# A change to a kernel

A Trainium2 kernel in raw Bass. Each change is traced through the code before it is run; then its result is given, and at the end why.

## The inputs

From the reference program:

~~~python
kernel_name = 'mk_adj_resnorm_d2_adj_r2_2f5a1f'
_drawn_inputs = setup_inputs
def setup_inputs(seed: int=0):
    np.random.seed(seed)
    _w = jnp.asarray
    def _rec_inputs():
        import jax
        import jax.numpy as jnp
        _gk = jax.random.key(seed)
        x = -9.806e-05 + 1 * jax.random.normal(jax.random.fold_in(_gk, 1), (4096, 64), jnp.float32)
        _a = jax.random.bernoulli(jax.random.fold_in(_gk, 2), 0.000488281, (4096, 4096))
        _a = jnp.logical_or(_a, jnp.swapaxes(_a, -1, -2))
        _a = jnp.logical_or(_a, jnp.eye(4096, dtype=bool))
        adj = _a.astype(jnp.int32)
        return (x, adj)
    x, adj = _rec_inputs()
    def _L0_gnn_setup():
        import jax, jax.numpy as jnp
        import numpy as np
        N = 4096
        D = 64
        NEG_INF = -9000000000000000.0
        LEAKY_SLOPE = 0.01
        key = jax.random.key(seed)
        k1, k2, k3 = jax.random.split(key, 3)
        h = jax.random.normal(k1, (N, D), dtype=jnp.float32)
        adj = jax.random.randint(k2, (N, N), 0, 2, dtype=jnp.int32)
        bound = float(np.sqrt(6.0 / (2 * D + 1)))
        a = jax.random.uniform(k3, (2 * D, 1), dtype=jnp.float32, minval=-bound, maxval=bound)
        return {'h': h, 'adj': adj, 'a': a}
    _L0_gnn_all = _L0_gnn_setup()
    _L0_gnn_in = {k: v for k, v in _L0_gnn_all.items() if k in ('a',)}
    del _L0_gnn_all
    def _L1_gnn_setup():
        import jax, jax.numpy as jnp
        import numpy as np
        ALPHA = 0.2
        NEG_INF = -9000000000000000.0
        key = jax.random.key(seed)
        k1, k2, k3, k4 = jax.random.split(key, 4)
        N, F_IN, F_OUT = (512, 64, 64)
        h = jax.random.normal(k1, (N, F_IN), dtype=jnp.float32)
        adj = jax.random.randint(k2, (N, N), 0, 2, dtype=jnp.int32)
        lim_W = 1.414 * np.sqrt(6.0 / (F_IN + F_OUT))
        W = jax.random.uniform(k3, (F_IN, F_OUT), minval=-lim_W, maxval=lim_W, dtype=jnp.float32)
        lim_a = 1.414 * np.sqrt(6.0 / (2 * F_OUT + 1))
        a = jax.random.uniform(k4, (2 * F_OUT, 1), minval=-lim_a, maxval=lim_a, dtype=jnp.float32)
        return {'h': h, 'adj': adj, 'W': W, 'a': a}
    _L1_gnn_all = _L1_gnn_setup()
    _L1_gnn_in = {k: v for k, v in _L1_gnn_all.items() if k in ('W', 'a')}
    del _L1_gnn_all
    return {'x': x, 'adj': adj, 'L0_gnn_a': _L0_gnn_in['a'], 'L1_gnn_W': _L1_gnn_in['W'], 'L1_gnn_a': _L1_gnn_in['a']}
def setup_inputs(seed=0):
    import zlib
    import numpy as np
    out = dict(_drawn_inputs(seed))
    spreads = {}
    factors = {}
    for name, (base, spread) in spreads.items():
        noise = np.random.default_rng([zlib.crc32(name.encode()), seed]).standard_normal(out[name].shape)
        drawn = base * np.exp(spread * noise) if base else spread * noise
        out[name] = jnp.asarray(drawn.astype(out[name].dtype))
    for name, factor in factors.items():
        out[name] = (out[name] * factor).astype(out[name].dtype)
    return out
~~~

## The kernel

This version passes the check below. Parts that the changes do not touch are left out, as marked.

~~~python
from contextlib import ExitStack
import concourse.bass as bass
from concourse import mybir
P = 128
N = 4096
F = 64
NQ = 8
TI = 4
KB = 8
NB = 4
ROWS = TI * P
KP = 2
NU = KB // KP
UW = KP * P
LEAD = 2
FD = F + 1
PD = F + 2
SPLIT = 3
WC = SPLIT * FD
SR = 4
# ... lines 21 to 25 left out
WORD = 0xFFFFFFFF
# ... lines 27 to 35 stand in the diff
F32 = mybir.dt.float32
# ... lines 37 to 43 left out
def fast_attention(nc, x, adj, a0, w1, a1, x1_dram, out, flag, stored):
    with ExitStack() as ctx:
        def sb(name, shape, dt):
            return ctx.enter_context(nc.sbuf_tensor(name, shape, dt))
        def ps(name, shape, dt):
            return ctx.enter_context(nc.psum_tensor(name, shape, dt))
        def sem(name):
            return ctx.enter_context(nc.semaphore(name))
        mask_t = sb("mask_t", [P, NQ, KB, TI, P], U32)
        enc = sb("enc", [P, NU, TI, UW], F32)
        odd = sb("odd", [P, KP * TI * P], U32)
# ... lines 55 to 62 stand in the diff
        xout = sb("xout", [P, TI, F], F32)
        ident = sb("ident", [P, P], F32)
        ones = sb("ones", [P, 1], F32)
        share = sb("share", [P, 1], F32)
        att1 = sb("att1", [F, 2], F32)
        proj = sb("proj", [P, 2, PD], F32)
        dcol = sb("dcol", [P, 2, KB * NB], F32)
        scol = sb("scol", [P, 2, NQ, TI], F32)
        scur = sb("scur", [P, TI], F32)
        dcen = sb("dcen", [P, KB * NB], F32)
        scen = sb("scen", [P, 2, NQ * TI], F32)
        bcol = sb("bcol", [P, 2, KB * NB], F32)
        acol = sb("acol", [P, 2, 2, NQ, TI], F32)
# ... lines 76 to 80 left out
        cmax = sb("cmax", [P, 2, 2], F32)
        meanv = sb("meanv", [P, F], F32)
        small = sb("small", [P, 6, TI], F32)
        bst = sb("bst", [P, TI, 6], F32)
        mv = sb("mv", [P, TI, 2], F32)
# ... lines 86 to 92 left out
        s_prod, d_prod, x_chunks = spare(NQ - 1, 1), spare(NQ - 2, 0), spare(NQ - 2, 1)
        acc = [ps(f"acc{t}", [P, 512], F32) for t in range(TI)]
        tb = ps("tb", [P, TI, P], F32)
        pg = ps("pg", [P, 512], F32)
        srcb = ps("srcb", [P, 2, 512], F32)
        x_landed = [sem(f"x_landed{i}") for i in range(2)]
# ... lines 99 to 113 left out
        s_first = sem("s_first")
        d_mult = sem("d_mult")
        s_set = sem("s_set")
        d_set = sem("d_set")
        looked = sem("looked")
        turned = sem("turned")
        masked = sem("masked")
        rows_turned = sem("rows_turned")
        xt_set = sem("xt_set")
        projected = sem("projected")
        grp_set = sem("grp_set")
# ... lines 125 to 130 left out
        cmax_set = sem("cmax_set")
        dcen_set = sem("dcen_set")
        b_set = sem("b_set")
        scen_set = sem("scen_set")
        a_set = sem("a_set")
        w_prod = sem("w_prod")
        w_vec = sem("w_vec")
        w_act = sem("w_act")
        limits = sem("limits")
# ... lines 140 to 145 stand in the diff
        negs = sem("negs")
# ... lines 147 to 150 left out
        pdone = [sem(f"pdone{i}") for i in range(2)]
        recips = sem("recips")
# ... lines 153 to 159 stand in the diff
        rstd_end = sem("rstd_end")
        out_end = sem("out_end")
        adj_v = adj.rearrange("(q p t) (u j) -> q u p t j", t=TI, p=P, u=NU)
        x_v = x.rearrange("(h q p t) d -> h p q (t d)", h=2, t=TI, p=P)
# ... lines 164 to 171 stand in the diff
        pos16 = pos[:, :, :, :].rearrange("p r i b -> p r (i b)").bitcast(U16)
        neg8 = neg[:, :, :, :].bitcast(FP8)
        pos8 = pos[:, :, :, :].bitcast(FP8)
        part = scr[:, 0, :].rearrange("p (t s c) -> p t s c", t=TI, s=2)
        num = scr[:, 1, 0:TI * FD].rearrange("p (t c) -> p t c", t=TI)
        tmp = scr[:, 1, TI * FD:2 * TI * FD].rearrange("p (t c) -> p t c", t=TI)
        zero_row, den, rden, var, rstd, mhalf = (small[:, i, :] for i in range(6))
        def wide(col, c):
            return col.unsqueeze(2).broadcast_to([P, TI, c])
        def later(count):
            return not isinstance(count, int) or count > 0
        def apart(eng, count):
            if not isinstance(count, int):
                eng.nop(nofuse=True)
        def is_first(q):
# ... lines 187 to 192 stand in the diff
            for layer in range(2):
                body(layer, 0)
                body(layer, 1)
                with eng.Fori(0, (NQ - 4) // 2) as i:
                    body(layer, 2 * i + 2)
# ... lines 198 to 203 stand in the diff
            return q + (k + steps) // KB, (k + steps) % KB
        def before(layer, q):
            if is_first(q):
                return None if layer == 0 else (0, NQ - 1, NQ - 1)
            return layer, q - 1, NQ * layer + q - 1
        def multiply(eng, ops, layer, g):
            n = NQ * layer + g
            cs = slice(NB * g, NB * g + NB)
            if layer == 1:
# ... lines 213 to 229 stand in the diff
                .then_inc(done, 1)
            eng.wait_ge(done, base + 2)
            ops.tensor_tensor(num, num, tmp, ALU.add).then_inc(done, 1)
        def epilogue_empty_rows(eng, ops, layer, q, Q):
# ... lines 234 to 269 left out
        def epilogue_norm(eng, ops, layer, q, Q):
            done, end = pdone[layer], EPI[layer] * (q + 1)
            numf = num[:, :, 0:F]
            eng.wait_ge(bn_done, TI * (Q + 1))
            apart(eng, q)
            ops.tensor_scalar(var, mv[:, :, 1], EPS, None, ALU.add).then_inc(done, 1)
            eng.wait_ge(done, end - 3)
            if ops is nc.gpsimd:
                ops.tensor_tensor(rstd, var, mhalf, ALU.pow).then_inc(done, 1)
            ops.tensor_tensor(numf, numf, wide(mv[:, :, 0], F), ALU.subtract).then_inc(done, 1)
        def epilogue_end(eng, ops, layer, q, Q):
            done, end = pdone[layer], EPI[layer] * (q + 1)
            numf = num[:, :, 0:F]
            eng.wait_ge(done, end - 1)
            if later(Q):
                eng.wait_ge(stored, 16 * Q)
            if layer == 1:
                eng.wait_ge(rows_turned, NQ)
            elif later(q):
                eng.wait_ge(rows_turned, q)
            ops.tensor_tensor(xout[:, :, :], numf, wide(rstd, F), ALU.mult).then_inc(done, 1)
# ... lines 291 to 308 left out
            def body(layer, q):
                if before(layer, q) is not None:
                    store(*before(layer, q)[0:2])
                if layer == 1:
                    load_resid(q)
# ... lines 314 to 317 left out
        def _(pool):
# ... lines 319 to 337 left out
            pool.wait_ge(x_landed[1], 16)
# ... lines 339 to 341 left out
            pool.wait_ge(ones_col, 1)
# ... lines 343 to 349 stand in the diff
                stages = {0: epilogue_sums, 1: epilogue_empty_rows, 2: epilogue_divide, 4: epilogue_norm,
                          5: epilogue_end}
                loads = {0: (0,), 2: (1,), 4: (2,), 6: (3,)} if layer == 0 and not (is_first(q) or is_last(q)) else {}
# ... lines 353 to 360 stand in the diff
                    for g in groups.get(k, ()):
# ... lines 362 to 370 stand in the diff
        def _(act):
            for h in range(2):
                act.dma_start(x_chunks[:, h * half:(h + 1) * half].rearrange("p (k b) d -> p k (b d)", b=NB), x_v[h])\
                    .then_inc(x_landed[h], 16)
            act.wait_ge(x_landed[0], 16)
            nc.scalar.copy(val[:, 0:half, 0:F], x_chunks[:, 0:half]).then_inc(val_set, 1)
            act.wait_ge(x_landed[1], 16)
            nc.scalar.copy(val[:, half:, 0:F], x_chunks[:, half:]).then_inc(val_set, 1)
            act.wait_ge(wt_turned, 1)
            nc.scalar.copy(wt[:, :], tb[0:F, 0, :]).then_inc(wt_copied, 1)
            def exps_of_d(layer, c0, c1, n):
                act.wait_ge(dcen_set, n + 1)
# ... lines 383 to 398 stand in the diff
            def compare(layer, q, k):
                Q = NQ * layer + q
# ... lines 401 to 410 left out
                for b in range(NB):
                    c = NB * k + b
                    ins = nc.scalar.activation(neg[:, k % SR, :, b], srcb[:, q % 2, :], ACT.Sign,
                                               bias=dcol[:, layer, c:c + 1])
                ins.then_inc(signs, 1)
            def body(layer, q):
# ... lines 417 to 432 stand in the diff
                        if k >= 5:
                            keep_parts(1, k - 5)
# ... lines 435 to 449 stand in the diff
        def _(dve):
            def look(n):
                dve.wait_ge(masked, KP * (n + 1))
                dve.wait_ge(looked, n + 1)
                nc.vector.scalar_tensor_tensor(odd[:, :], mask_pairs[:, n, :], NOT_BINARY, odd[:, :],
                                               ALU.bitwise_and, ALU.bitwise_or).then_inc(looked, 1)
# ... lines 456 to 464 left out
            def spread_max(layer):
                dve.wait_ge(stat_turned, layer + 1)
                nc.vector.tensor_reduce(gst[0:1, 0:1], pg[0:1, 0:P], AX.X, ALU.max).then_inc(gst_set, 1)
            def centre(layer, c0, c1):
                dve.wait_ge(cmax_set, layer + 1)
                nc.vector.tensor_scalar(dcen[:, c0:c1], dcol[:, layer, c0:c1], cmax[:, layer, 0:1], ABOVE,
                                        ALU.subtract, ALU.min).then_inc(dcen_set, 1)
# ... lines 472 to 504 stand in the diff
                    .then_inc(negs, 1)
            def positive(layer, q, k):
                u = KB * (NQ * layer + q) + k
                bits = mask_t[:, q, k, :, :].rearrange("p t i -> p (t i)").bitcast(U16)
                if later(u - MR + 1):
                    dve.wait_ge(mm_done, u - MR + 1)
                dve.wait_ge(negs, u + 1)
                nc.vector.tensor_tensor(pos16[:, k % MR, :], neg16[:, k % SR, :], bits, ALU.bitwise_xor)\
                    .then_inc(poss, 1)
# ... lines 514 to 527 left out
            def take_reciprocal(layer, q):
                dve.wait_ge(pdone[layer], EPI[layer] * q + 5)
                nc.vector.reciprocal(rden, den).then_inc(recips, 1)
            def take_stats(layer, q, Q):
                dve.wait_ge(pdone[layer], EPI[layer] * (q + 1) - 4)
                for t in range(TI):
                    nc.vector.bn_stats(bst[:, t, :], num[:, t, 0:F]).then_inc(bn_part, 1)
                dve.wait_ge(bn_part, TI * (Q + 1))
                apart(dve, q)
                for t in range(TI):
# ... lines 538 to 546 stand in the diff
                v = pg[:, 0:TI * PD].rearrange("p (b c) -> p b c", c=PD)
                vv = val[:, :, :].rearrange("p (g b) c -> p g b c", b=NB)
                dd = dcol[:, 1, :].rearrange("p (g b) -> p g b", b=NB)
                nc.vector.tensor_copy(vv[:, g, :, 0:F], v[:, :, 0:F]).then_inc(grp_set, 1)
                nc.vector.tensor_copy(dd[:, g, :], v[:, :, F]).then_inc(grp_set, 1)
                nc.vector.tensor_copy(scol[:, 1, g, :], v[:, :, F + 1]).then_inc(grp_set, 1)
# ... lines 553 to 568 left out
            def set_flag():
                dve.wait_ge(ok_turned, 1)
                nc.vector.tensor_reduce(ok[0:1, 1:2], pg[0:1, P:2 * P], AX.X, ALU.min).then_inc(ok_set, 1)
                dve.wait_ge(ok_set, 3)
# ... lines 573 to 579 stand in the diff
                return nc.vector.tensor_tensor(out[:, c0:c1], x_chunks[:, c0:c1], over_rows(att0[:, which, :], c1 - c0),
                                               ALU.mult)
            dve.wait_ge(a_landed, 16)
            dve.wait_ge(x_landed[0], 16)
            times(0, half, 1, d_prod).then_inc(d_mult, 1)
            times(0, TI, 0, s_prod).then_inc(s_first, 1)
# ... lines 586 to 606 left out
            centre(0, 0, KB * NB)
# ... lines 608 to 633 stand in the diff
                        extract(*ahead(layer, q, k, 1))
                    if done is not None and k == 0:
                        sum_parts(*done)
# ... lines 637 to 658 stand in the diff
                    if layer == 1 and is_second(q) and k == 0:
                        take_mean(1)
# ... lines 661 to 675 stand in the diff
                        elif layer == 0:
# ... lines 677 to 681 left out
                    if layer == 0 and is_last(q):
# ... lines 683 to 689 left out
                        if k in (3, 4):
# ... lines 691 to 711 stand in the diff
                        dve.wait_ge(mm_done, KB * (Q + 1))
# ... lines 713 to 765 stand in the diff
        def _(pe):
# ... lines 767 to 792 left out
            def turn_group(g):
# ... lines 794 to 799 stand in the diff
                for h in range(TI // 2):
                    ins = nc.tensor.transpose(pg[:, h * P:(h + 1) * P],
                                              xout[:, 2 * h:2 * h + 2, :].rearrange("p t d -> p (t d)"), ident[:, :])
                ins.then_inc(rows_turned, 1)
# ... lines 804 to 809 left out
            def products(layer, q, k, between):
                Q = NQ * layer + q
# ... lines 812 to 817 left out
                for t in range(TI):
# ... lines 819 to 823 left out
                    for b in range(NB):
                        c = NB * k + b
                        for side, m in enumerate((pos8[:, k % MR], neg8[:, k % SR])):
                            first = k == 0 and b == 0 and side == 0
                            last = k == KB - 1 and b == NB - 1 and side == 1
                            ins = nc.tensor.matmul(
                                acc[t][:, side * WC:(side + 1) * WC], m[:, t * P:(t + 1) * P, b],
                                wmov[:, c, side * WC:(side + 1) * WC], start=first, stop=last, skip_group_check=True)
# ... lines 832 to 842 stand in the diff
            nc.tensor.transpose(tb[0:F, 0, :], wl1[:, :], ident[:, :]).then_inc(wt_turned, 1)
# ... lines 844 to 851 left out
            def body(layer, q):
                Q = NQ * layer + q
                done = before(layer, q)
                for k in range(KB):
# ... lines 856 to 887 stand in the diff
                            spread_rows(NQ, 0)
                    products(layer, q, k, between)
            all_supertiles(pe, body)
def general_attention(nc, x, adj, a0, w1, a1, out):
# ... lines 892 to 895 left out
    with ExitStack() as ctx:
        def sb(name, shape, dt):
            return ctx.enter_context(nc.sbuf_tensor(name, shape, dt))
        def sem(name):
            return ctx.enter_context(nc.semaphore(name))
# ... lines 901 to 905 left out
        mhalf = sb("g_mhalf", [P, 1], F32)
# ... lines 907 to 923 left out
        mv = sb("g_mv", [P, 2], F32)
        var = sb("g_var", [P, 1], F32)
        rstd = sb("g_rstd", [P, 1], F32)
        spread_ps = ctx.enter_context(nc.psum_tensor("g_spread_ps", [P, TI, P], F32))
        turn_ps = ctx.enter_context(nc.psum_tensor("g_turn_ps", [P, 2, TI, P], F32))
        sum_ps = ctx.enter_context(nc.psum_tensor("g_sum_ps", [P, F], F32))
# ... lines 930 to 944 left out
        steps = sem("g_steps")
# ... lines 946 to 958 left out
        def apart(eng, count):
            if not isinstance(count, int):
                eng.nop(nofuse=True)
# ... lines 962 to 1173 left out
~~~

## The check

Each version is built for the chip and then run in the instruction-level simulator with its race detector on. The run must end, and the outputs must be finite and agree with the reference within bounds. A version can fail by a data race, a semaphore race, a deadlock, NaN or inf, wrong values, a read of memory that it has not written, or a refusal by the build. The simulator fills memory that was never written with NaN and refuses most reads of bytes that still belong to an earlier tile. The race detector takes semaphore waits and drains, with what follows from them, as order. Queue order serves between TensorE's matmuls and transposes, except in the row-tile case below; on another engine it does not order a compute instruction's write after an earlier compute instruction's read, whatever the distance. It also counts as data races, when nothing orders them, two engines on one PSUM bank and 32-partition quadrant, reads included; two matmuls from different row tiles of one tiling mode into one bank and quadrant; and two Pool instructions in which different Q7 cores both read or both write the same 16 partitions, the cores being counted from each operand's start partition. A wait on an engine's compute instruction covers its earlier compute instructions. Most reads of SBUF or PSUM bytes last written under another tensor's name are refused, padding included.

## Change 1, to the kernel above

~~~diff
--- before.py
+++ after.py
@@ -27,9 +27,11 @@
 NOT_BINARY = 0xC7C7C7C7
 EPI = (13, 17)
 EARLY = 6
-LOOK = (1, 2, 4, 5)
-LATE = NU * (NQ - 2)
+LOOKS = {2: (5, 6), NQ - 2: (4, 5, 6)}
+LATE_LOOKS = {1: (2, 4, 6), NQ - 1: (1, 2, 3)}
+LATE = 11
 WEIGH = 2
+MEAN_STEPS = (1, 2, 4, 5)
 ALU = mybir.AluOpType
 ACT = mybir.ActivationFunctionType
 AX = mybir.AxisListType
@@ -55,8 +57,9 @@
         neg = sb("neg", [P, SR, ROWS, NB], I8)
         pos = sb("pos", [P, MR, ROWS, NB], I8)
         wmov = sb("wmov", [P, KB * NB, 2 * WC], BF16)
+        vsum = sb("vsum", [P, 2, F], F32)
         val = sb("val", [P, KB * NB, FD], F32)
-        split = sb("split", [P, 1, NB, 2, 2, FD], F32)
+        split = sb("split", [P, NB, 2, 2, FD], F32)
         xt = sb("xt", [P, TI // 2, P], F32)
         scr = sb("scr", [P, 2, 2 * TI * FD], F32)
         resid = sb("resid", [P, TI, F], F32)
@@ -140,6 +143,7 @@
         ok_set = sem("ok_set")
         ok_turned = sem("ok_turned")
         flag_set = sem("flag_set")
+        val_summed = sem("val_summed")
         mean_ps = sem("mean_ps")
         mean_set = sem("mean_set")
         signs = sem("signs")
@@ -153,7 +157,9 @@
         bn_part = sem("bn_part")
         bn_done = sem("bn_done")
         elu_exp = sem("elu_exp")
-        tile_end = sem("tile_end")
+        tile_summed = sem("tile_summed")
+        side_scaled = sem("side_scaled")
+        tile_added = sem("tile_added")
         rows_end = sem("rows_end")
         low_end = sem("low_end")
         var_end = sem("var_end")
@@ -164,8 +170,15 @@
         x1_v = x1_dram.rearrange("(q p t) d -> q p (t d)", t=TI, p=P)
         out_v = out.rearrange("(q p t) d -> q p (t d)", t=TI, p=P)
         half = NQ * TI // 2
-        top = split[:, :, :, :, :, :].rearrange("p n b s r c -> p (n b s r c)").bitcast(BF16)\
-            .rearrange("p (n b s r c h) -> p n b s r c h", n=1, b=NB, s=2, r=2, h=2)[:, :, :, :, :, :, 1]
+        lots = NB * 2 * 2 * FD
+        other_split = [flat[:, 0:lots].rearrange("p (b s r c) -> p b s r c", b=NB, s=2, r=2) for flat in (
+            mask_t[:, NQ - 3].rearrange("p k t i -> p (k t i)").bitcast(F32),
+            enc[:, 1:3].rearrange("p u t j -> p (u t j)"))]
+        def parts_of(layer, g):
+            return split[:, :, :, :, :] if g % 2 == 0 else other_split[layer]
+        def top_of(layer, g):
+            return parts_of(layer, g).rearrange("p b s r c -> p (b s r c)").bitcast(BF16)\
+                .rearrange("p (b s r c h) -> p b s r c h", b=NB, s=2, r=2, h=2)[:, :, :, :, :, 1]
         enc8 = enc[:, :, :, :].bitcast(FP8)
         mask_pairs = mask_t[:, :, :, :, :].rearrange("p q (u k) t i -> p (q u) (k t i)", u=NU)
         neg16 = neg[:, :, :, :].rearrange("p r i b -> p r (i b)").bitcast(U16)
@@ -187,6 +200,8 @@
             return isinstance(q, int) and q == 0
         def is_second(q):
             return isinstance(q, int) and q == 1
+        def is_last_but_one(q):
+            return isinstance(q, int) and q == NQ - 2
         def is_last(q):
             return isinstance(q, int) and q == NQ - 1
         def all_supertiles(eng, body):
@@ -198,6 +213,8 @@
                     body(layer, 2 * i + 3)
                 body(layer, NQ - 2)
                 body(layer, NQ - 1)
+        def s_lots(layer, q):
+            return 6 if layer else 2 if q < 2 else 4
         def ahead(layer, q, k, steps):
             if layer == 1 or is_last(q) and k + steps >= KB:
                 return None
@@ -213,17 +230,18 @@
                 eng.wait_ge(grp_set, 3 * (g + 1))
                 eng.wait_ge(b_set, 4 if g < EARLY else 2 * (g - EARLY) + 6)
                 eng.wait_ge(mm_done, KB * (NQ - 1) + g + 1)
-            if later(n):
-                eng.wait_ge(w_vec, WEIGH * n)
-                eng.wait_ge(w_act, n)
-            ops.tensor_tensor(split[:, 0, :, :, 0, :], val[:, cs, :].unsqueeze(2).broadcast_to([P, NB, 2, FD]),
+                eng.wait_ge(turned, KB * (NQ - 1) + 6 if g % 2 else 1)
+            if n > 1:
+                eng.wait_ge(w_vec, WEIGH * (n - 1))
+                eng.wait_ge(w_act, n - 1)
+            ops.tensor_tensor(parts_of(layer, g)[:, :, :, 0, :], val[:, cs, :].unsqueeze(2).broadcast_to([P, NB, 2, FD]),
                               bcol[:, :, cs].rearrange("p s b -> p b s").unsqueeze(3).broadcast_to([P, NB, 2, FD]),
                               ALU.mult).then_inc(w_prod, 1)
         def epilogue_sums(eng, ops, layer, q, Q):
             done, base = pdone[layer], EPI[layer] * q
             numf, tmpf = num[:, :, 0:F], tmp[:, :, 0:F]
             eng.wait_ge(acc_free, TI * (Q + 1))
-            eng.wait_ge(a_set, 2 * (layer + 1))
+            eng.wait_ge(a_set, s_lots(layer, q))
             ops.tensor_tensor(num, part[:, :, 0, :], wide(acol[:, layer, 0, q, :], FD), ALU.mult)\
                 .then_inc(done, 1)
             ops.tensor_tensor(tmp, part[:, :, 1, :], wide(acol[:, layer, 1, q, :], FD), ALU.mult)\
@@ -343,7 +361,7 @@
             pool.wait_ge(b_set, 2)
             for g in range(KB):
                 multiply(pool, nc.gpsimd, 0, g)
-                if g % KP == 0:
+                if g % KP == 1:
                     load_adj(1, g // KP)
             def body(layer, q):
                 done = before(layer, q)
@@ -353,8 +371,6 @@
                 groups = {}
                 if layer == 0 and is_last(q):
                     groups = {6: (2, 3, 4)}
-                if layer == 1 and is_first(q):
-                    groups = {}
                 for k in range(KB):
                     for u in loads.get(k, ()):
                         load_adj(q + 1, u)
@@ -362,9 +378,32 @@
                         multiply(pool, nc.gpsimd, 1, g)
                     if done is not None and k in stages:
                         stages[k](pool, nc.gpsimd, *done)
+                    if layer == 0 and k == 3 and q >= 2:
+                        add_values(q - 2)
+            def change_layers():
+                multiply(pool, nc.gpsimd, 1, 5)
+                add_values(NQ - 2)
+                multiply(pool, nc.gpsimd, 1, 6)
+                pool.wait_ge(pdone[0], EPI[0] * NQ - 3)
+                nc.gpsimd.tensor_tensor(rstd, var, mhalf, ALU.pow).then_inc(pdone[0], 1)
+                multiply(pool, nc.gpsimd, 1, 7)
+                add_values(NQ - 1)
+            def add_values(g):
+                pool.wait_ge(grp_set, 3 * g + 1)
+                v = val[:, NB * g:NB * g + NB, 0:F]
+                if g == 0:
+                    nc.gpsimd.tensor_tensor(vsum[:, :, :], v[:, 0:2], v[:, 2:4], ALU.add).then_inc(val_summed, 1)
+                else:
+                    for h in range(2):
+                        pool.wait_ge(val_summed, 2 * g - 1 + h)
+                        nc.gpsimd.tensor_tensor(vsum[:, :, :], vsum[:, :, :], v[:, 2 * h:2 * h + 2], ALU.add)\
+                            .then_inc(val_summed, 1)
             for layer in range(2):
                 for q in range(NQ):
-                    body(layer, q)
+                    if layer == 1 and is_first(q):
+                        change_layers()
+                    else:
+                        body(layer, q)
             pool.wait_ge(var_end, 1)
             nc.gpsimd.tensor_tensor(rstd, var, mhalf, ALU.pow).then_inc(rstd_end, 1)
         @block.scalar
@@ -383,16 +422,31 @@
                 nc.scalar.activation(bcol[:, 0, c0:c1], dcen[:, c0:c1], ACT.Exp).then_inc(b_set, 1)
                 nc.scalar.activation(bcol[:, 1, c0:c1], dcen[:, c0:c1], ACT.Exp, scale=SLOPE[layer])\
                     .then_inc(b_set, 1)
-            def exps_of_s(layer):
-                act.wait_ge(scen_set, 2 * (layer + 1))
+            def exps_of_s(layer, q0, q1):
+                act.wait_ge(scen_set, s_lots(layer, q0))
                 for side, scale in ((0, 1 - SLOPE[layer]), (1, SLOPE[layer] - 1)):
-                    nc.scalar.activation(acol[:, layer, side, :, :].rearrange("p q t -> p (q t)"),
-                                         scen[:, side, :], ACT.Exp, scale=scale).then_inc(a_set, 1)
+                    nc.scalar.activation(acol[:, layer, side, q0:q1, :].rearrange("p q t -> p (q t)"),
+                                         scen[:, side, TI * q0:TI * q1], ACT.Exp, scale=scale).then_inc(a_set, 1)
             def keep_parts(layer, g):
                 n = NQ * layer + g
                 w = wmov[:, NB * g:NB * g + NB].rearrange("p b (s c) -> p b s c", s=2)[:, :, :, 0:2 * FD]
                 act.wait_ge(w_vec, WEIGH * n + 1)
-                nc.scalar.copy(w, top[:, 0].rearrange("p b s r c -> p b s (r c)")).then_inc(w_act, 1)
+                nc.scalar.copy(w, top_of(layer, g).rearrange("p b s r c -> p b s (r c)")).then_inc(w_act, 1)
+            def copy_turned(g):
+                act.wait_ge(rows_turned, g + 1)
+                if later(g):
+                    act.wait_ge(projected, g)
+                apart(act, g)
+                nc.scalar.copy(xt[:, :, :], pg[:, 0:TI * F].rearrange("p (h i) -> p h i", i=P)).then_inc(xt_set, 1)
+            def group_values(g):
+                act.wait_ge(projected, g + 1)
+                apart(act, g)
+                v = pg[:, 0:TI * PD].rearrange("p (b c) -> p b c", c=PD)
+                vv = val[:, :, :].rearrange("p (g b) c -> p g b c", b=NB)
+                dd = dcol[:, 1, :].rearrange("p (g b) -> p g b", b=NB)
+                nc.scalar.copy(vv[:, g, :, 0:F], v[:, :, 0:F]).then_inc(grp_set, 1)
+                nc.scalar.copy(dd[:, g, :], v[:, :, F]).then_inc(grp_set, 1)
+                nc.scalar.copy(scol[:, 1, g, :], v[:, :, F + 1]).then_inc(grp_set, 1)
             def elu(q):
                 act.wait_ge(pdone[1], EPI[1] * q + 9)
                 nc.scalar.activation(tmp[:, :, 0:F], tmp[:, :, 0:F], ACT.Exp).then_inc(elu_exp, 1)
@@ -417,16 +471,19 @@
                 done = before(layer, q)
                 for k in range(KB):
                     if layer == 1 and is_first(q) and k == KB - 1:
-                        compare(1, 1, 0)
                         exps_of_d(1, NB * (EARLY + 1), NB * KB, 3)
-                    if not (layer == 1 and is_second(q) and k == 0):
-                        compare(layer, q, k)
+                    compare(layer, q, k)
                     if layer == 0 and is_first(q):
                         if k == 0:
                             exps_of_d(0, 0, KB * NB, 0)
-                        keep_parts(0, k)
-                        if k == 3:
-                            exps_of_s(0)
+                        else:
+                            keep_parts(0, k - 1)
+                        if k == KB - 1:
+                            keep_parts(0, k)
+                        if k == 6:
+                            exps_of_s(0, 0, 2)
+                    if layer == 0 and is_second(q) and k == KB - 1:
+                        exps_of_s(0, 2, NQ)
                     if layer == 0 and is_last(q):
                         if k == 2:
                             exps_of_d(1, 0, NB * EARLY, 1)
@@ -435,15 +492,22 @@
                     if layer == 1 and is_first(q):
                         if k == 1:
                             exps_of_d(1, NB * EARLY, NB * (EARLY + 1), 2)
-                        if k < 4:
-                            keep_parts(1, k + 3)
-                        if k == 7:
-                            keep_parts(1, 7)
+                        if k in (0, 1, 4, 5, 7):
+                            keep_parts(1, {0: 3, 1: 4, 4: 5, 5: 6, 7: 7}[k])
                     if layer == 1 and is_second(q) and k == 1:
-                        exps_of_s(1)
+                        exps_of_s(1, 0, NQ)
+                    if layer == 0 and done is not None and k == 0 and not is_second(q):
+                        group_values(q - 2)
+                    if layer == 0 and done is not None and k == KB - 1 and not is_last(q):
+                        copy_turned(done[1])
                     if done is not None and done[0] == 1 and k == 5:
                         elu(done[1])
             all_supertiles(act, body)
+            act.wait_ge(pdone[1], EPI[1] * (NQ - 1))
+            for t in range(TI):
+                act.wait_ge(tile_summed, t + 1)
+                nc.scalar.activation(num[:, t, :], part[:, t, 0, :], ACT.Copy, scale=acol[:, 1, 0, NQ - 1, t:t + 1])\
+                    .then_inc(side_scaled, 1)
             act.wait_ge(low_end, 1)
             nc.scalar.activation(tmp[:, :, 0:F], tmp[:, :, 0:F], ACT.Exp).then_inc(elu_exp, 1)
         @block.vector
@@ -472,33 +536,36 @@
             def take_max(layer):
                 dve.wait_ge(max_spread, layer + 1)
                 nc.vector.tensor_copy(cmax[:, layer, 0:1], pg[:, P:P + 1]).then_inc(cmax_set, 1)
-            def clip_s(layer):
-                flat = scol[:, layer, :, :].rearrange("p q t -> p (q t)")
-                nc.vector.tensor_scalar(scen[:, 0, :], flat, cmax[:, layer, 0:1], 0.0, ALU.add, ALU.min)\
+            def clip_s(layer, q0, q1):
+                flat, cs = scol[:, layer, q0:q1, :].rearrange("p q t -> p (q t)"), slice(TI * q0, TI * q1)
+                nc.vector.tensor_scalar(scen[:, 0, cs], flat, cmax[:, layer, 0:1], 0.0, ALU.add, ALU.min)\
                     .then_inc(scen_set, 1)
-                nc.vector.tensor_scalar(scen[:, 1, :], flat, cmax[:, layer, 0:1], 0.0, ALU.add, ALU.max)\
+                nc.vector.tensor_scalar(scen[:, 1, cs], flat, cmax[:, layer, 0:1], 0.0, ALU.add, ALU.max)\
                     .then_inc(scen_set, 1)
+            def sum_s(q0, q1, products, sums):
+                dve.wait_ge(s_first, products)
+                nc.vector.tensor_reduce(scol[:, 0, q0:q1, :].rearrange("p q t -> p (q t)"), s_prod[:, TI * q0:TI * q1],
+                                        AX.X, ALU.add).then_inc(s_set, 1)
+                dve.wait_ge(s_set, sums)
             def set_scur(Q, layer, q):
                 if later(Q):
                     dve.wait_ge(spread, Q)
                 nc.vector.tensor_copy(scur[:, :], scol[:, layer, q, :]).then_inc(scur_set, 1)
             def weigh(layer, g):
                 n = NQ * layer + g
-                rest = split[:, 0, :, :, 1, :]
+                both, top = parts_of(layer, g), top_of(layer, g)
+                rest = both[:, :, :, 1, :]
                 w = wmov[:, NB * g:NB * g + NB].rearrange("p b (s r c) -> p b s r c", s=2, r=SPLIT)
                 dve.wait_ge(w_prod, n + 1)
-                nc.vector.tensor_tensor(rest, split[:, 0, :, :, 0, :], top[:, 0, :, :, 0, :], ALU.subtract)\
+                nc.vector.tensor_tensor(rest, both[:, :, :, 0, :], top[:, :, :, 0, :], ALU.subtract)\
                     .then_inc(w_vec, 1)
                 dve.wait_ge(w_vec, WEIGH * n + 1)
-                nc.vector.tensor_tensor(w[:, :, :, 2, :], rest, top[:, 0, :, :, 1, :], ALU.subtract)\
+                nc.vector.tensor_tensor(w[:, :, :, 2, :], rest, top[:, :, :, 1, :], ALU.subtract)\
                     .then_inc(w_vec, 1)
             def negative(layer, q, k):
                 u = KB * (NQ * layer + q) + k
                 bits = mask_t[:, q, k, :, :].rearrange("p t i -> p (t i)").bitcast(U16)
-                if layer == 1 and is_first(q) and k == KB - 1:
-                    dve.wait_ge(signs, u + 2)
-                else:
-                    dve.wait_ge(signs, u + 1)
+                dve.wait_ge(signs, u + 1)
                 if layer == 0:
                     dve.wait_ge(masked, u + 1)
                 nc.vector.tensor_tensor(neg16[:, k % SR, :], neg16[:, k % SR, :], bits, ALU.bitwise_and)\
@@ -538,9 +605,7 @@
                     nc.vector.bn_aggr(mv[:, t, :], bst[:, t, :]).then_inc(bn_done, 1)
             def copy_turned(g):
                 dve.wait_ge(rows_turned, g + 1)
-                if later(g):
-                    dve.wait_ge(projected, g)
-                apart(dve, g)
+                dve.wait_ge(projected, g)
                 nc.vector.tensor_copy(xt[:, :, :], pg[:, 0:TI * F].rearrange("p (h i) -> p h i", i=P)).then_inc(xt_set, 1)
             def group_values(g):
                 dve.wait_ge(projected, g + 1)
@@ -573,7 +638,7 @@
                 nc.vector.tensor_scalar(flag[0:1, 0:1], ok[0:1, 1:2], 0.5, None, ALU.is_lt).then_inc(flag_set, 1)
             def take_mean(layer):
                 dve.wait_ge(mean_ps, layer + 1)
-                shares = srcb[:, 1, :] if layer == 0 else pg[:, :]
+                shares = pg[:, :] if layer == 0 else pg[:, 0:2 * F]
                 nc.vector.tensor_reduce(meanv[:, :], shares.rearrange("p (c f) -> p f c", f=F), AX.X, ALU.add)\
                     .then_inc(mean_set, 1)
             def times(c0, c1, which, out):
@@ -608,26 +673,48 @@
             times(TI, half, 0, s_prod).then_inc(s_first, 1)
             extract(0, 0)
             weigh(0, 0)
+            def change_layers():
+                done = before(1, 0)
+                for k in range(KB):
+                    if k == 6:
+                        group_values(NQ - 1)
+                        dve.wait_ge(grp_set, 3 * NQ)
+                        centre(1, NB * (EARLY + 1), NB * KB)
+                        clip_s(1, 0, NQ)
+                    if k == 7:
+                        weigh(1, 7)
+                    negative(1, 0, k)
+                    positive(1, 0, k)
+                    if k == 0:
+                        sum_parts(*done)
+                    if k == 1:
+                        epilogue_sums(dve, nc.vector, *done)
+                    if k == 2:
+                        epilogue_empty_rows(dve, nc.vector, *done)
+                        take_reciprocal(*done[0:2])
+                        set_scur(NQ + 1, 1, 1)
+                    if k == 3:
+                        epilogue_divide(dve, nc.vector, *done)
+                        take_stats(*done)
+                        epilogue_norm(dve, nc.vector, *done)
+                    if k == 4:
+                        epilogue_end(dve, nc.vector, *done)
+                        weigh(1, 5)
+                    if k == 5:
+                        copy_turned(NQ - 1)
+                        weigh(1, 6)
             def body(layer, q):
+                if layer == 1 and is_first(q):
+                    change_layers()
+                    return
                 Q = NQ * layer + q
                 done = before(layer, q)
                 for k in range(KB):
-                    if layer == 1 and is_first(q):
-                        if k == 6:
-                            copy_turned(NQ - 1)
-                        if k == 7:
-                            group_values(NQ - 1)
-                            dve.wait_ge(grp_set, 3 * NQ)
-                            centre(1, NB * (EARLY + 1), NB * KB)
-                            clip_s(1)
                     if done is not None and done[0] == 1:
                         if k == 3:
                             take_reciprocal(*done[0:2])
                         if k == 7:
                             take_stats(*done)
-                    if layer == 1 and is_first(q) and k == 7:
-                        multiply(dve, nc.vector, 1, 7)
-                        weigh(1, 7)
                     negative(layer, q, k)
                     positive(layer, q, k)
                     if ahead(layer, q, k, 1):
@@ -637,22 +724,23 @@
                     if layer == 0 and is_first(q) and k < KB - 1:
                         weigh(0, k + 1)
                     if done is not None and done[0] == 0:
-                        if k == 2 + layer:
+                        if k == 2:
                             take_reciprocal(*done[0:2])
-                        if k == 3 + layer:
+                        if k == 3:
                             take_stats(*done)
-                        if layer == 0 and k == 6:
+                        if layer == 0 and is_last(q) and k == 6:
                             copy_turned(done[1])
-                        if layer == 0 and k == 7:
+                        if layer == 0 and is_last(q) and k == 7:
                             group_values(done[1])
-                    if layer == 0 and k in LOOK and not is_first(q) and not is_last(q):
-                        look(NU * (q - 1) + LOOK.index(k))
+                    if layer == 0 and not (is_first(q) or is_second(q) or is_last(q)):
+                        steps = LOOKS[NQ - 2 if is_last_but_one(q) else 2]
+                        if k in steps:
+                            look(2 * q - 4 + steps.index(k))
                     if layer == 1 and not is_first(q):
-                        if k == LOOK[0]:
-                            look(q + (LATE - 1))
-                        if is_last(q) and k == LOOK[1]:
-                            look(NU * NQ - 1)
-                        if is_last(q) and k == LOOK[2]:
+                        steps = LATE_LOOKS[NQ - 1 if is_last(q) else 1]
+                        if k in steps:
+                            look(3 * q + (LATE - 3 + steps.index(k)))
+                        if is_last(q) and k == 4:
                             judge()
                         if is_last(q) and k == KB - 1:
                             set_flag()
@@ -661,15 +749,21 @@
                     if layer == 1 and is_second(q) and k == 1:
                         find_limits(1)
                     if layer == 0 and is_first(q):
-                        if k == 0:
+                        if k == 1:
+                            sum_s(1, 2, 2, 2)
+                        if k == 4:
+                            clip_s(0, 0, 2)
+                        if k == 6:
+                            take_mean(0)
+                    if layer == 0 and is_second(q):
+                        if k == 1:
+                            sum_s(2, 4, 2, 3)
+                        if k == 4:
                             times(half, NQ * TI, 0, s_prod).then_inc(s_first, 1)
-                        if k == 2:
-                            take_mean(0)
-                            dve.wait_ge(s_first, 3)
-                            nc.vector.tensor_reduce(scol[:, 0, 1:, :].rearrange("p q t -> p (q t)"), s_prod[:, TI:],
-                                                    AX.X, ALU.add).then_inc(s_set, 1)
-                            dve.wait_ge(s_set, 2)
-                            clip_s(0)
+                        if k == 5:
+                            sum_s(4, NQ, 3, 4)
+                        if k == 6:
+                            clip_s(0, 2, NQ)
                     if k == 2:
                         if not is_last(q):
                             set_scur(Q + 1, layer, q + 1)
@@ -691,21 +785,15 @@
                             multiply(dve, nc.vector, 1, k - 3)
                         if k >= 3:
                             weigh(1, k - 3)
-                    if layer == 1 and is_first(q):
-                        if k == 0:
+                        if k == KB - 1:
                             dve.wait_ge(grp_set, 3 * (NQ - 1))
                             centre(1, NB * EARLY, NB * (EARLY + 1))
-                            multiply(dve, nc.vector, 1, 5)
-                            weigh(1, 5)
-                        if k == 1:
-                            multiply(dve, nc.vector, 1, 6)
-                            weigh(1, 6)
             def finish():
                 q, Q = NQ - 1, 2 * NQ - 1
                 numf, tmpf = num[:, :, 0:F], tmp[:, :, 0:F]
                 dve.wait_ge(pdone[1], EPI[1] * q)
-                dve.wait_ge(a_set, 4)
-                for t in range(TI):
+                dve.wait_ge(a_set, s_lots(1, q))
+                def sum_tile(t):
                     if t < TI - 1:
                         dve.wait_ge(acc_ready, (TI - 1) * Q + t + 1)
                     else:
@@ -713,53 +801,51 @@
                     nc.vector.tensor_reduce(
                         part[:, t, :, :],
                         acc[t][:, 0:2 * WC].rearrange("p (s r c) -> p s c r", s=2, r=SPLIT),
-                        AX.X, ALU.add).then_inc(tile_end, 1)
-                    dve.wait_ge(tile_end, 3 * t + 1)
-                    nc.vector.tensor_scalar(num[:, t, :], part[:, t, 0, :], acol[:, 1, 0, q, t:t + 1], None, ALU.mult)\
-                        .then_inc(tile_end, 1)
-                    dve.wait_ge(tile_end, 3 * t + 2)
+                        AX.X, ALU.add).then_inc(tile_summed, 1)
+                def add_sides(t):
+                    dve.wait_ge(side_scaled, t + 1)
                     nc.vector.scalar_tensor_tensor(num[:, t, :], part[:, t, 1, :], acol[:, 1, 1, q, t:t + 1],
-                                                   num[:, t, :], ALU.mult, ALU.add).then_inc(tile_end, 1)
-                dve.wait_ge(tile_end, 3 * TI)
+                                                   num[:, t, :], ALU.mult, ALU.add).then_inc(tile_added, 1)
+                sum_tile(0)
+                for t in range(1, TI):
+                    sum_tile(t)
+                    add_sides(t - 1)
+                add_sides(TI - 1)
+                dve.wait_ge(tile_added, TI)
                 nc.vector.tensor_scalar(zero_row, num[:, :, F], LEAST, None, ALU.is_lt).then_inc(rows_end, 1)
                 dve.wait_ge(rows_end, 1)
                 nc.vector.tensor_tensor(den, num[:, :, F], zero_row, ALU.add).then_inc(rows_end, 1)
-                for t in range(TI):
-                    ins = nc.vector.scalar_tensor_tensor(num[:, t, 0:F], meanv[:, :], zero_row[:, t:t + 1],
-                                                         num[:, t, 0:F], ALU.mult, ALU.add)
-                ins.then_inc(rows_end, 1)
+                nc.vector.tensor_tensor(tmpf, wide(zero_row, F), meanv[:, :].unsqueeze(1).broadcast_to([P, TI, F]), ALU.mult)\
+                    .then_inc(rows_end, 1)
                 dve.wait_ge(rows_end, 2)
                 nc.vector.reciprocal(rden, den).then_inc(recips, 1)
+                dve.wait_ge(rows_end, 3)
+                nc.vector.tensor_tensor(numf, numf, tmpf, ALU.add).then_inc(rows_end, 1)
                 dve.wait_ge(recips, 2 * NQ)
-                dve.wait_ge(rows_end, 3)
-                for t in range(TI):
-                    ins = nc.vector.tensor_scalar(tmp[:, t, 0:F], num[:, t, 0:F], rden[:, t:t + 1], 0.0, ALU.mult, ALU.min)
-                ins.then_inc(low_end, 1)
+                dve.wait_ge(rows_end, 4)
+                nc.vector.tensor_tensor(numf, numf, wide(rden, F), ALU.mult).then_inc(rows_end, 1)
+                dve.wait_ge(rows_end, 5)
+                nc.vector.tensor_scalar(tmpf, numf, 0.0, None, ALU.min).then_inc(low_end, 1)
                 dve.wait_ge(res_landed, 16 * NQ)
-                for t in range(TI):
-                    ins = nc.vector.tensor_scalar(num[:, t, 0:F], num[:, t, 0:F], rden[:, t:t + 1], 0.0, ALU.mult, ALU.max)
-                ins.then_inc(rows_end, 1)
-                dve.wait_ge(rows_end, 4)
-                nc.vector.tensor_tensor(numf, numf, resid[:, :, :], ALU.add).then_inc(rows_end, 1)
-                dve.wait_ge(rows_end, 5)
+                nc.vector.scalar_tensor_tensor(numf, numf, 0.0, resid[:, :, :], ALU.max, ALU.add).then_inc(rows_end, 1)
+                dve.wait_ge(rows_end, 6)
                 dve.wait_ge(elu_exp, NQ)
                 nc.vector.scalar_tensor_tensor(numf, tmpf, -1.0, numf, ALU.add, ALU.add).then_inc(rows_end, 1)
-                dve.wait_ge(rows_end, 6)
+                dve.wait_ge(rows_end, 7)
                 for t in range(TI):
                     ins = nc.vector.bn_stats(bst[:, t, :], num[:, t, 0:F])
                 ins.then_inc(rows_end, 1)
-                dve.wait_ge(rows_end, 7)
+                dve.wait_ge(rows_end, 8)
                 for t in range(TI):
                     ins = nc.vector.bn_aggr(mv[:, t, :], bst[:, t, :])
                 ins.then_inc(rows_end, 1)
-                dve.wait_ge(rows_end, 8)
+                dve.wait_ge(rows_end, 9)
                 nc.vector.tensor_scalar(var, mv[:, :, 1], EPS, None, ALU.add).then_inc(var_end, 1)
+                nc.vector.tensor_tensor(numf, numf, wide(mv[:, :, 0], F), ALU.subtract).then_inc(rows_end, 1)
+                dve.wait_ge(rows_end, 10)
                 dve.wait_ge(rstd_end, 1)
                 dve.wait_ge(stored, 16 * (2 * NQ - 1))
-                for t in range(TI):
-                    ins = nc.vector.tensor_scalar(xout[:, t, :], num[:, t, 0:F], mv[:, t, 0:1], rstd[:, t:t + 1],
-                                                  ALU.subtract, ALU.mult)
-                ins.then_inc(out_end, 1)
+                nc.vector.tensor_tensor(xout[:, :, :], numf, wide(rstd, F), ALU.mult).then_inc(out_end, 1)
             all_supertiles(dve, body)
             finish()
         @block.tensor
@@ -794,6 +880,8 @@
                 pe.wait_ge(pdone[0], EPI[0] * (g + 1))
                 if later(g):
                     pe.wait_ge(grp_set, 3 * g)
+                else:
+                    pe.wait_ge(mean_set, 1)
                 if is_last(g):
                     pe.wait_ge(cmax_set, 2)
                 apart(pe, g)
@@ -832,11 +920,16 @@
                     if k == KB - 1 and t < TI - 1:
                         ins.then_inc(acc_ready, 1)
                 ins.then_inc(mm_done, 1)
-            def mean_rows(out, values):
-                for c in range(0, NQ * TI, KB):
-                    ins = nc.tensor.matmul(out, share[:, :].broadcast_to([P, P]), values[:, c:c + KB, 0:F],
-                                           start=c == 0, stop=c == NQ * TI - KB)
-                ins.then_inc(mean_ps, 1)
+            def mean_pass(i):
+                if i == 0:
+                    for h in range(2):
+                        pe.wait_ge(x_landed[h], 16)
+                    pe.wait_ge(cmax_set, 1)
+                last = i == len(MEAN_STEPS) - 1
+                ins = nc.tensor.matmul(pg[:, :], share[:, :].broadcast_to([P, P]), x_chunks[:, i * KB:(i + 1) * KB],
+                                       start=i == 0, stop=last)
+                if last:
+                    ins.then_inc(mean_ps, 1)
             pe.wait_ge(ones_set, 3)
             pe.wait_ge(ident_set, 1)
             pe.wait_ge(w_landed, 16 * 4)
@@ -856,32 +949,29 @@
                     def between():
                         if ahead(layer, q, k, LEAD):
                             turn_masks(*ahead(layer, q, k, LEAD))
-                        if layer == 0 and is_first(q) and k == 1:
-                            for i in range(2):
-                                pe.wait_ge(x_landed[i], 16)
-                            mean_rows(srcb[:, 1, :], x_chunks)
+                        if layer == 0 and is_first(q) and k in MEAN_STEPS:
+                            mean_pass(MEAN_STEPS.index(k))
                         if layer == 1 and is_second(q) and k == 0:
-                            pe.wait_ge(grp_set, 3 * NQ)
-                            mean_rows(pg[:, :], val)
+                            pe.wait_ge(val_summed, 2 * NQ - 1)
+                            nc.tensor.matmul(pg[:, 0:2 * F], share[:, :].broadcast_to([P, P]), vsum[:, :, :],
+                                             start=True, stop=True).then_inc(mean_ps, 1)
                         if layer == 0 and done is not None:
                             if k == 5:
                                 turn_group(done[1])
                             if k == 6:
                                 project_group(done[1])
+                        if layer == 1 and is_first(q) and k == 4:
+                            turn_group(NQ - 1)
                         if layer == 1 and is_first(q) and k == 5:
                             project_group(NQ - 1)
                     if layer == 0 and is_last(q) and k == 1:
                         pe.wait_ge(grp_set, 3 * (NQ - 2))
                         turn_stat(1)
                         spread_stat(1)
-                    if layer == 1 and is_first(q) and k == 5:
-                        turn_group(NQ - 1)
                     if layer == 1 and is_last(q) and k == 6:
                         pe.wait_ge(ok_set, 2)
                         nc.tensor.transpose(pg[0:1, P:2 * P], ok[:, 0:1], ident[:, :]).then_inc(ok_turned, 1)
                     if k == 3:
-                        if layer == 0 and is_first(q):
-                            pe.wait_ge(mean_set, 1)
                         if not is_last(q):
                             spread_rows(Q + 1, (q + 1) % 2)
                         elif layer == 0:
~~~

### Trace

1. Hunks in order.
- Constants: `LOOKS`, `LATE_LOOKS`, `LATE = 11`, `MEAN_STEPS`.
- New `vsum` (512 B a partition). `split` keeps its size without the unit axis. New semaphores `val_summed`, `tile_summed`, `side_scaled`, `tile_added`.
- `parts_of`: odd groups use `mask_t[:, 5]` (layer 0) or `enc[:, 1:3]` (layer 1).
- `s_lots` gives the `scen_set`/`a_set` counts.
- `multiply` waits are one group looser, plus a wait on `turned`.
- Pool: `change_layers`, `add_values`, later `load_adj(1, ..)`.
- ACT: split `exps_of_s`, `copy_turned`, `group_values`, new `keep_parts` times, last-tile scaling.
- DVE: split `sum_s`/`clip_s`, `change_layers`, new looks, rewritten `finish`.
- PE: layer 0 mean goes in four passes to `pg`; layer 1 mean is one matmul over `vsum`; `turn_group(7)` moves to k=4.

2. Double-buffered split. Group n reuses the buffer of n-2, except n=9, which is the first in `enc[:, 1:3]`. `if n > 1` waits `w_vec >= 2*(n-1)` and `w_act >= n-1`, which count groups 0..n-2 complete. For n=2 that is 2 and 1, for n=9 16 and 8, for n=15 28 and 14. Closed. Size: 4*2*2*65 = 1040 words. `mask_t[:, 5]` has 4096, `enc[:, 1:3]` has 2048. The tensor names are their own.

3. Is `enc[:, 1:3]` still being turned when group 1 of layer 1 is written? Units 1 and 2 hold k=2..5, so the last turn is number 56+6 = 62, and the wait is `KB * (NQ - 1) + 6` = 62. DVE reaches `multiply(dve, .., 1, 1)` at (0,7,k=4). PE issues the turn for k=5 in `between` of k=3, after `positive` of k=3 and `extract` of k=4, both behind DVE already. No cycle. Slot 5 of `mask_t` takes real masks only from about q=4, long after the waits of q=1 cover the readers.

4. Layer 0 startup. ACT now runs `keep_parts(0, k-1)` at k. DVE `weigh(0, k+1)` needs product n=k+1, hence `w_act >= k`, hence `keep_parts(0, k-1)` at ACT k, which follows the compare that DVE already used. PE k=6 needs group 6, copied at ACT k=7; compare 7 reuses slot 3, whose matmuls are old. Pool's `load_adj(1, 3)` follows g=7 and needs only turns issued by PE k=5. Closed.

5. Scores. `s_first`: chunks 0..3 give 1, 4..15 give 2, the rest 3. `sum_s(1,2,2,2)` at q=0 k=1 precedes `set_scur` of q=1 at k=2. At q=1, `sum_s(2,4,2,3)` reads chunks 8..15, present at 2. `sum_s(4,NQ,3,4)` follows `times` of k=4. `scen_set` and `a_set` reach 2, 4, 6, as `s_lots` asks. ACT waits for count 4 at (0,1,7), after DVE k=6, while PE k=6 waits for ACT's `xt_set`; DVE k=6 needs only the turn in PE's k=5 `between`. No cycle.

6. The mean. `mean_pass` waits `cmax_set >= 1` before writing `pg`, so the printed `take_max` read is over. Each moving operand is 8*64 = 512 columns. `start` only on pass 0 clears only bank `pg`; the matmuls between go to other banks. `turn_group(0)` waits `mean_set >= 1`. `spread_rows(1, 1)` lost that wait, but the mean no longer sits in `srcb[:, 1]`. Closed.

7. Moved group work. ACT handles g=0..5: `copy_turned` at q=g+1, k=7, and `group_values` at q=g+2, k=0. DVE handles 6 and 7. `turn_group(g)` waits `grp_set >= 3g`, so ACT's `pg` read precedes the next PE write; `turn_stat` waits for 18. DVE's first `grp_set` increment needs `projected >= 7`, which follows 18, so the producers do not overlap. Hidden lines hold DVE's column maximum reader; nothing is claimed about them.

8. `add_values`. Counts are 1 + 2*7 = 15 = `2 * NQ - 1`. Each in-place add waits on its predecessor. Could PE overwrite `pg` in (1,1,0) while DVE still reads group 7? Pool waits only 22 in `add_values(7)`, but earlier, in `multiply(.., 1, 7)`, it waits 24; all three copies are covered. Both halves summed with `share` give the same mean.

9. Layer change. Pool: `multiply(1,5)` needs `w_act >= 12`, given at ACT (1,0,0). `multiply(1,6)` needs 13 and `b_set >= 6`, both at ACT k=1, with the centring at DVE (0,7,7). Then `pdone[0] >= 101` comes from DVE k=3, and pool's power gives the increment that `epilogue_end` needs for 103. DVE k=4 writes `xout`; PE turns in k=4 `between`; DVE k=5 copies; PE projects in k=5; DVE k=6 groups and centres; ACT k=7 gives `b_set` 8; pool multiplies 7; DVE k=7 weighs. Each link's needs lie behind it. The first DVE increment of `pdone[0]` follows 91, through `turn_group(6)` and `copy_turned(6)`.

10. Looks. q=2..5 give n=0..7, q=6 gives 8,9,10, layer 1 gives 3q+8..3q+10, that is 11 to 31. All 32 pairs are covered, and `judge` at k=4 follows the look of k=3.

11. `finish`. ACT scales tile t after `tile_summed >= t+1`; its own `acol` write is ordered through DVE's `a_set >= 6`. Waiting `pdone[1] >= 119` frees `num`. `rows_end` runs 1..10 with matching waits. `low_end`, `elu_exp` = 8 and `recips` = 16 fit. One access stands out: `tensor_scalar(tmpf, numf, ..)` reads `numf`, and `scalar_tensor_tensor(numf, numf, 0.0, resid..)` overwrites it with only `res_landed` between. By the check's text queue order does not cover this. The older lines have the same relation on `num[:, t, 0:F]` (minimum reads, then maximum writes, only `res_landed` between) and that version passed, so the relation is evidently not fatal there. Values: max(x,0)+resid then exp(min)-1 is the same formula.

12. Legality. The ACT copy takes a `[P, 1]` scale, which the Trainium skill's ScalarE page allows as a pointer operand. Pool touches only SBUF. The SBUF total cannot be formed, since `MR` and several tensors are hidden; the growth is 512 B.

13. Weighing. No count or cycle breaks. The riskiest new accesses are `enc[:, 1:3]` as product space, closed by `turned >= 62`, and the in-place `numf` step in `finish`, which closes only by comparison with the earlier passing pair. The forecast is that the version passes, with a data race as the main alternative.

Verdict before the run: it passes the check (chance of passing: 71 in 100).

### Result

The version failed with a semaphore race.

~~~text
SemaphoreRace: DVE (I-2546) waits for semaphore $143 w_prod >= 10, which can be met by Pool (I-487) (incremented it to 10) and also by DVE (I-2544) (incremented it to 11): on hardware the wait may pass after either.
~~~

## Trying a fix

The message's wait for w_prod >= 10 is DVE's `weigh(1, 1)`, where n = 9. Layer 0 gives Pool's products 1 to 8; DVE's `multiply` for groups 0 and 1 of layer 1 should give 9 and 10, and Pool's group 2 should give 11. Old `multiply` made Pool wait for w_vec >= 20 at n = 10, thus for the weighing of group 1. The change asks only 18 and w_act >= 9, which speak for group 0. Pool can therefore give 10 and DVE 11, as reported. Pool's group 2 must follow DVE's group 1 product. Waiting for w_prod >= 10 there supplies exactly that, and leaves both split buffers usable, where restoring the w_vec wait would not. Groups 3 to 7 stay with Pool, and `weigh(0, 7)` orders DVE's 9 after Pool's 8.

~~~diff
--- before.py
+++ after.py
@@ -235,4 +235,6 @@
                 eng.wait_ge(w_vec, WEIGH * (n - 1))
                 eng.wait_ge(w_act, n - 1)
+            if layer == 1 and g == 2:
+                eng.wait_ge(w_prod, n)
             ops.tensor_tensor(parts_of(layer, g)[:, :, :, 0, :], val[:, cs, :].unsqueeze(2).broadcast_to([P, NB, 2, FD]),
                               bcol[:, :, cs].rearrange("p s b -> p b s").unsqueeze(3).broadcast_to([P, NB, 2, FD]),
~~~

Pool's increment to 11 now follows a wait that needs both DVE products, so it is ordered after everything that the waits for 9 and 10 count. DVE reaches group 1 at k = 4 without needing Pool's group 2, so no cycle arises. No space or count changes. The main risk is a second fault hidden by the first, such as the in-place `numf` step in `finish` or the Pool and DVE handover at the layer change. Chance of passing: 74 in 100.

The patched version passed the check.

The run confirms that ordering Pool's group 2 product after DVE's group 1 product cures the race; the patched version was not run on a chip. It gives up the overlap of those two products and keeps the rest of the change. "Pool's group 2 must follow DVE's group 1 product" holds only while the two share `w_prod`; separate counters for even and odd groups would also do. The pass does not prove the `numf` overwrite in `finish`, where a wait for `low_end` would supply the order.

## Why change 1 failed

The deciding rule comes from the message: an increment that a wait does not count, but that can meet the wait in place of one that it counts, must be ordered after the wait or after the increments that it counts. Pool's increment for group 2 was ordered after neither. Before the change, the stricter `w_vec` and `w_act` waits in `multiply` kept the increments of `w_prod` in group order across both engines. The Trainium skill's VectorE page says DVE queue order does not make a read after write safe, so `weigh(1, 1)` could read an unfinished product in `enc`.

The trace in hindsight. Step 2 went wrong by omission. It derived that the new waits "count groups 0..n-2 complete" and closed on buffer reuse alone, without asking whether `w_prod`, read by `dve.wait_ge(w_prod, n + 1)`, still rose in group order. Step 3 visited DVE's g=1 product and step 9 the later Pool products, but neither asked who increments `w_prod`. Step 7 asked that very question for `grp_set`. Step 13's "No count or cycle breaks" was therefore false. Its "closed by `turned >= 62`" covered only the earlier use of `enc[:, 1:3]`, and not the read of the new product in `weigh(1, 1)`.

Step 11 closed the `numf` read and overwrite partly by likeness to the earlier version, which is no argument. The patched version still has that pair and passed the check, so the pair did not fail it there; this settles nothing about the chip.

To carry over. When double buffering loosens the wait before a producer, recheck each completion semaphore that producers on different engines share: for two groups that are made by different engines and that the looser wait no longer keeps apart, ask whether the later one's increment can arrive first and meet the earlier one's wait.
